# A change to a kernel

A Trainium2 kernel in raw Bass. Each change is traced through the code before it is run; then its result is given, and at the end why.

## The inputs

The reference program's inputs, by name, type and shape:

~~~text
x: float32 [16, 256, 256]
ctx_1024: float32 [16, 256, 256]
L0_attn_Wqkv: float32 [256, 768]
L0_attn_Wproj: float32 [256, 256]
L0_attn_lambda_q1: float32 [128]
L0_attn_lambda_k1: float32 [128]
L0_attn_lambda_q2: float32 [128]
L0_attn_lambda_k2: float32 [128]
L0_xattn_w_q: float32 [256, 256]
L0_xattn_w_k: float32 [256, 256]
L0_xattn_w_v: float32 [256, 256]
L0_xattn_w_o: float32 [256, 256]
L0_xattn_b_o: float32 [256]
L0_ffn_sg_w: float32 [512, 256]
L0_ffn_su_w: float32 [512, 256]
L0_ffn_sd_w: float32 [256, 512]
L0_ffn_router_w: float32 [8, 256]
L0_ffn_routing_bias: float32 [8]
L0_ffn_wg: float32 [8, 512, 256]
L0_ffn_wu: float32 [8, 512, 256]
L0_ffn_wd: float32 [8, 256, 512]
L1_attn_in_proj_w: float32 [1288, 256]
L1_attn_conv_w: float32 [768, 1, 4]
L1_attn_conv_b: float32 [768]
L1_attn_norm_w: float32 [512]
L1_attn_out_proj_w: float32 [256, 512]
L1_attn_dt_bias: float32 [8]
L1_attn_A_log: float32 [8]
L1_attn_D_param: float32 [8]
L1_xattn_Wq: float32 [256, 256]
L1_xattn_bq: float32 [256]
L1_xattn_Wk: float32 [256, 256]
L1_xattn_bk: float32 [256]
L1_xattn_Wv: float32 [256, 256]
L1_xattn_bv: float32 [256]
L1_xattn_Wo: float32 [256, 256]
L1_xattn_bo: float32 [256]
L1_ffn_wi_w: float32 [1024, 256]
L1_ffn_wo_w: float32 [256, 1024]
L1_ffn_lora_As: float32 [8, 16, 256]
L1_ffn_lora_Bs: float32 [8, 1024, 16]
L1_ffn_top_k_indices: int32 [2]
L1_ffn_top_k_values: float32 [2]
~~~

## The kernel

This version passes the check below. Parts that the changes do not touch are left out, as marked.

~~~python
import math
from contextlib import ExitStack
import numpy as np
import concourse.bass as bass
import concourse.mybir as mybir
from concourse.alu_op_type import AluOpType as ALU
ACT = mybir.ActivationFunctionType
AX = mybir.AxisListType
F32 = mybir.dt.float32
F32R = mybir.dt.float32r
BF16 = mybir.dt.bfloat16
I32 = mybir.dt.int32
U32 = mybir.dt.uint32
P = 128
B = 16
# ... lines 16 to 23 left out
class Step:
    def __init__(self, j, c, count=B):
        self.j, self.c, self.count = j, c, count
    def at(self, d=0):
        return self.j * 2 + (self.c + d)
    def nth(self, d=0):
        return self.j + (self.c + d) // 2
    def parity(self, d=0):
        return (self.c + d) % 2
    def has(self, d):
        return not isinstance(self.j, int) or 0 <= self.at(d) < self.count
    def done(self, d=0):
        if isinstance(self.j, int):
# ... lines 37 to 56 left out
    def sb(self, name, shape, dt=F32):
        return self.stack.enter_context(self.nc.sbuf_tensor(f"{self.stage}_{name}", shape, dt))
# ... lines 59 to 81 left out
class RowNorm:
    def __init__(self, m, x_in, x_out, y_done):
# ... lines 84 to 89 left out
        self.gate, self.var_eps, self.rstd = m.sb("gate", [P, 1]), m.sb("var_eps", [P, QT]), m.sb("rstd", [P, QT])
# ... lines 91 to 107 left out
    def residual(self, dve, st, d, banks, row_scale=None):
# ... lines 109 to 113 left out
        for q in range(QT):
            if row_scale is None:
                last = dve.tensor_tensor(self.r[:, q, :], banks[q], self.x_res[p][:, q, :], ALU.add)
            else:
                last = dve.scalar_tensor_tensor(self.r[:, q, :], banks[q], row_scale[:, q:q + 1],
                                                self.x_res[p][:, q, :], ALU.mult, ALU.add)
# ... lines 120 to 124 left out
        dve.memset(self.gate[:], 0.0)
# ... lines 126 to 128 left out
        dve.tensor_scalar(self.var_eps[:], self.mv[:, :, 1], EPS, None, ALU.add).then_inc(self.eps_ready, 1)
# ... lines 130 to 144 left out
def cross_attention(nc, stage, x_in, x_out, ctx_t, weights, biases, bias_cols, consts, causal):
# ... lines 146 to 151 left out
    with ExitStack() as stack:
# ... lines 153 to 187 left out
        gate = m.sb("gate", [P, 1])
# ... lines 189 to 443 left out
        def _(act):
# ... lines 445 to 467 left out
            def load_row(st, d, tile):
                p = st.parity(d)
                act.wait_ge(maxT_kept, st.at(d) * 2 + tile + 1)
                for ab in range(2):
                    at = ab * HALF + TERMS
                    row = q_stack[p][at:at + 1, tile * 4:(tile + 1) * 4, :].bitcast(F32)
                    act.dma_start(row.rearrange("o c (q t) -> o (c q) t", q=QT),
# ... lines 475 to 540 left out
        def _(dve):
# ... lines 542 to 572 left out
            def norm_rows(st):
# ... lines 574 to 578 left out
                dve.tensor_tensor(r[:].rearrange("p q d -> p (q d)"), misc[:],
                                  x_res[p][:].rearrange("p q d -> p (q d)"), ALU.add).then_inc(r_ready, 1)
# ... lines 581 to 584 left out
                dve.memset(gate[:], 0.0)
# ... lines 586 to 588 left out
                dve.tensor_scalar(var_eps[:], mv[:, :, 1], EPS, None, ALU.add).then_inc(eps_ready, 1)
# ... lines 590 to 612 left out
        def _(pool):
# ... lines 614 to 619 left out
            zero = pool.to_reg(0.0) if causal else None
# ... lines 621 to 629 left out
            def mask_probs(st, i):
# ... lines 631 to 633 left out
                pool.affine_select(diagonal, diagonal, [[0, 2], [0, 2], [1, P]], ALU.is_ge, zero, base=0,
# ... lines 635 to 645 left out
            def pad_v(st):
# ... lines 647 to 650 left out
                for par in range(2):
                    for k in range(QT):
                        src, bias = (z.rearrange("p (h a e) -> p h a e", a=2, e=HD)[:, :, par, :]
                                     for z in (v_full[:, k, :], bvo[:, 0, :]))
                        last = pool.tensor_tensor(v_pad[p][:, k, :, par, par, :], src, bias, ALU.add)
# ... lines 656 to 660 left out
            def body(st):
                for i in range(PAIRS):
# ... lines 663 to 675 left out
                    if i == 5 and st.has(-1):
                        p = st.parity(-1)
                        pool.wait_ge(res_loaded[p], (st.nth(-1) + 1) * 16)
                        for q in range(QT):
                            last = pool.tensor_tensor(x_res[p][:, q, :], x_res[p][:, q, :], bvo[:, 1, :], ALU.add)
# ... lines 681 to 686 left out
def self_attention(nc, stage, x_in, x_out, weights, w_out, lambdas, coef_parts, lambda_init, consts, aside):
# ... lines 688 to 693 left out
    with ExitStack() as stack:
# ... lines 695 to 740 left out
        gate = m.sb("gate", [P, 1])
# ... lines 742 to 1128 left out
        def _(dve):
# ... lines 1130 to 1133 left out
            dve.tensor_reduce(lam_sum[:], lam_mul[:], AX.X, ALU.add).then_inc(lam_step, 1)
# ... lines 1135 to 1141 left out
            dve.tensor_scalar(lam[:, 1:2], lam[:, 0:1], lambda_init, None, ALU.add).then_inc(lam_step, 1)
            dve.wait_ge(lam_step, 4)
            dve.scalar_tensor_tensor(coef[:], parts[:, 1:2], lam[:, 1:2], parts[:, 0:1],
                                     ALU.mult, ALU.add).then_inc(lam_step, 1)
# ... lines 1146 to 1172 left out
            def norm_rows(st):
# ... lines 1174 to 1178 left out
                dve.tensor_tensor(r[:].rearrange("p q d -> p (q d)"), misc[:],
                                  x_res[p][:].rearrange("p q d -> p (q d)"), ALU.add).then_inc(r_ready, 1)
# ... lines 1181 to 1184 left out
                dve.memset(gate[:], 0.0)
# ... lines 1186 to 1188 left out
                dve.tensor_scalar(var_eps[:], mv[:, :, 1], EPS, None, ALU.add).then_inc(eps_ready, 1)
# ... lines 1190 to 1217 left out
        def _(pool):
# ... lines 1219 to 1223 left out
            zero = pool.to_reg(0.0)
            def mask_probs(st, d, i):
# ... lines 1226 to 1228 left out
                pool.affine_select(diagonal, diagonal, [[0, 2], [0, 2], [1, P]], ALU.is_ge, zero, base=0,
# ... lines 1230 to 1240 left out
            def pad_v(st):
# ... lines 1242 to 1245 left out
                for par in range(2):
                    zeros = v_pad[p][:, :, par, 1 - par, :]
                    pool.tensor_tensor(v_pad[p][:, :, par, par, :], v_nat[:], zeros,
                                       ALU.add).then_inc(v_padded, 1)
# ... lines 1250 to 1265 left out
            def split_q(st, part):
                pool.wait_ge(qhi_ready, 2 * st.done(3) - 1 + part)
                at = slice(2 * part, 2 * part + 2)
                pool.tensor_tensor(q_split[:, 1, :, at, :], q_full[:, :, at, :], q_split[:, 0, :, at, :].bitcast(F32),
                                   ALU.subtract).then_inc(qlo_ready, 1)
            def body(st):
                for i in range(PAIRS):
                    d, pair = now(st, i)
                    if st.has(d):
                        mask_probs(st, d, pair)
                    if i in (0, 4, 8, 12) and st.has(0):
                        part_o(st, 0, i // 4)
                    if i in (6, 8) and st.has(3):
                        split_q(st, i // 2 - 3)
                    if i == 4 and st.has(-1):
                        pool.wait_ge(eps_ready, st.done(-1))
                        pool.tensor_tensor(rstd[:], var_eps[:], neg_half[:], ALU.pow).then_inc(rstd_ready, 1)
                    if i == 10 and st.has(2):
                        pad_v(st)
                    if i in (1, 9) and st.has(1):
                        sort_q(st, 1 + i // 4)
                    if i == 15 and st.has(2):
                        sort_k(st)
                    if i == 11 and st.has(3):
                        pool.wait_ge(khi_ready, st.done(3))
                        pool.tensor_tensor(k_split[:, 1, :], k_full[:], k_split[:, 0, :].bitcast(F32),
                                           ALU.subtract).then_inc(klo_ready, 1)
            run(pool, body)
NE, TOP, FF = 8, 2, 512
TILE = 256
TQ = TILE // P
SHARED = B * S // TILE
ROUTED = B * S * TOP // TILE + NE - 1
ALL_TILES = ROUTED + SHARED
DEPTH = B * S // TILE
def mixture_of_experts(nc, stage, x_tiles, x_out, prefilled, swdge, router, router_bias, experts_in, experts_out,
                       tables, consts):
    NT = B * QT
    slot0 = SHARED * TILE
    y_tiles = nc.dram_tensor(f"{stage}_y_tiles", (ALL_TILES * TILE, D), F32, kind="Internal").ap()
    with ExitStack() as outer:
        keep = Memory(nc, outer, stage + "k")
        slot = [keep.sb(f"slot{k}", [P, NT], U32) for k in range(TOP)]
        weight = [keep.sb(f"weight{k}", [P, NT]) for k in range(TOP)]
        x_in = x_tiles[0:slot0, :]
        expert_tiles(nc, stage + "e", x_in, x_tiles, y_tiles, slot, weight, router, router_bias, experts_in,
                     experts_out, tables, consts, prefilled, swdge[0:2], swdge[2:4], swdge[4])
        combine(nc, stage + "c", x_in, x_out, y_tiles, slot, weight, swdge[5:8])
def expert_tiles(nc, stage, x_in, x_tiles, y_tiles, slot, weight, router, router_bias, experts_in, experts_out,
                 tables, consts, prefilled, in_loaded, out_loaded, scattered):
    NT = B * QT
    WT = FF // P
    PAIRS = WT // 2
    WIN, WOUT = 2 * KT * FF, WT * D
    GROUP = 4
    SCANS = B
    with ExitStack() as stack:
        m = Memory(nc, stack, stage)
        x_tok = m.sb("x_tok", [P, NT, D])
        ident = m.sb("ident", [P, P])
        rw = m.sb("rw", [P, KT, NE])
        bias = m.sb("bias", [P, NE])
        table = m.sb("table", [P, 4 * P])
        before, ones = table[:, 0:P], table[:, P:2 * P]
        falling = table[:, 2 * P:2 * P + NE]
        steps = table[:, 2 * P + NE:2 * P + NE + DEPTH]
        tile_no = table[:, 2 * P + NE + DEPTH:2 * P + NE + DEPTH + ROUTED]
        part_no = table[:, 3 * P:3 * P + 1]
        scan = [m.sb(f"scan{i}", [P, KT, S]) for i in range(2)]
        full = lambda name: m.sb(name, [P, NT, NE])
        logit, mag, low, e_mag, e_low, den, prob = (full(n) for n in ("logit", "mag", "low", "e_mag", "e_low",
                                                                       "den", "prob"))
        hit, key, rest, both, mine, place = (full(n) for n in ("hit", "key", "rest", "both", "mine", "place"))
        sel = [full(f"sel{k}") for k in range(TOP)]
        total = [full(f"total{i}") for i in range(2)]
        own = full("own")
        top = [m.sb(f"top{k}", [P, NT]) for k in range(TOP)]
        slot_f = m.sb("slot_f", [P, NT])
        pick, den2, rden = m.sb("pick", [P, NT]), m.sb("den2", [P, NT]), m.sb("rden", [P, NT])
        over = m.sb("over", [P, NE, DEPTH])
# ... lines 1346 to 1355 stand in the diff
        in_lo = [m.sb(f"in_lo{i}", [P, WIN], F32R) for i in range(2)]
        out_hi = [m.sb(f"out_hi{i}", [P, WOUT], F32R) for i in range(2)]
        out_lo = [m.sb(f"out_lo{i}", [P, WOUT], F32R) for i in range(2)]
        x_t = [m.sb(f"x_t{i}", [P, TQ, D]) for i in range(2)]
        x_hi = [m.sb(f"x_hi{i}", [P, KT, TILE], F32R) for i in range(2)]
        x_lo = [m.sb(f"x_lo{i}", [P, KT, TILE], F32R) for i in range(2)]
        silu = [m.sb(f"silu{i}", [P, 2 * TILE]) for i in range(PAIRS)]
        h = [m.sb(f"h{i}", [P, 2 * TILE]) for i in range(PAIRS)]
        h_hi = [[m.sb(f"h_hi{i}{f}", [P, 2, TILE], F32R) for f in range(PAIRS)] for i in range(2)]
        h_lo = [[m.sb(f"h_lo{i}{f}", [P, 2, TILE], F32R) for f in range(PAIRS)] for i in range(2)]
        y = [m.sb(f"y{i}", [P, TQ, D]) for i in range(2)]
        xT_ps = m.ps("xT_ps")
        g_ps = [m.ps(f"g_ps{i}") for i in range(PAIRS)]
        u_ps = [m.ps(f"u_ps{i}") for i in range(PAIRS)]
        y_ps = [m.ps(f"y_ps{i}") for i in range(2)]
        route_ps = m.ps("route_ps")
        logit_ps, prefix_ps = route_ps[:, 0:NT * NE], route_ps[:, NT * NE:2 * NT * NE]
        total_ps = logit_ps
        loaded, raw_loaded = m.sem("loaded"), m.sem("raw_loaded")
        x_there = m.sems("x_there", B // GROUP)
        scan_done, scan_kept, logit_done = m.sem("scan_done"), m.sem("scan_kept"), m.sem("logit_done")
        logit_ready, mag_ready, exp_ready = m.sem("logit_ready"), m.sem("mag_ready"), m.sem("exp_ready")
        low_ready = m.sem("low_ready")
        both_ready, prefix_done, step_done = m.sem("both_ready"), m.sem("prefix_done"), m.sem("step_done")
        slot_ready, zero_set = m.sem("slot_ready"), m.sem("zero_set")
        gate_set = m.sem("gate_set")
        row_ready, rows_named = m.sem("row_ready"), m.sem("rows_named")
        inhi_ready = m.sem("inhi_ready")
        inlo_ready = m.sem("inlo_ready")
        outhi_ready, outlo_ready = m.sem("outhi_ready"), m.sem("outlo_ready")
        x_loaded, stored = m.sems("x_loaded"), m.sems("stored")
        xT_done, xhi_ready, xlo_ready = m.sem("xT_done"), m.sem("xhi_ready"), m.sem("xlo_ready")
        gu_done, silu_ready, h_ready = m.sem("gu_done"), m.sem("silu_ready"), m.sem("h_ready")
        hhi_ready, hlo_ready, down_done = m.sem("hhi_ready"), m.sem("hlo_ready"), m.sem("down_done")
        y_kept = m.sem("y_kept")
        x_rows = x_tiles.rearrange("(i q p) d -> i p q d", q=TQ, p=P)
        y_rows = y_tiles.rearrange("(i q p) d -> i p q d", q=TQ, p=P)
        run = lambda eng, body: batches(eng, body, -1, ALL_TILES + 1, SHARED + 3, 4, ALL_TILES)
        block = m.block()
        def shared(st, d=0):
            return isinstance(st.j, int) and st.at(d) < SHARED
        def sets(st, d=0):
            n = st.at(d) - SHARED + 2
            return min(max(n, 1), ROUTED + 1) if isinstance(st.j, int) else n
        def turn(st, d=0):
            return st.nth(d) - SHARED // 2 + 1
        def buffer(st, d=0):
            return 0 if shared(st, d) else 1 - st.parity(d)
        def fresh(st, d=0):
            return st.has(d) and not shared(st, d)
        def gate_cols(t, k, f):
            return t[:, k * FF + f * P:k * FF + (f + 1) * P]
        def up_cols(t, k, f):
            return t[:, (KT + k) * FF + f * P:(KT + k) * FF + (f + 1) * P]
        @block.sync
        def _(sp):
            for dst, src in ((ident[:], consts["ident"]), (rw[:], router), (bias[:], router_bias.partition_broadcast(P)),
                             (table[:], tables)):
                sp.dma_start(dst, src).then_inc(loaded, 16)
            xs = x_in.rearrange("(g q p) d -> g p q d", q=GROUP * QT, p=P)
            for g in range(B // GROUP):
                sp.dma_start(x_tok[:, g * GROUP * QT:(g + 1) * GROUP * QT, :], xs[g]).then_inc(x_there[g], 16)
                if g == 0:
                    sp.dma_start(in_raw[0][:], experts_in[0:P, :]).then_inc(raw_loaded, 16)
                    sp.dma_start(out_raw[0][:], experts_out[0:P, :]).then_inc(raw_loaded, 16)
            def body(st):
                if fresh(st, 2):
                    if fresh(st):
                        sp.wait_ge(xT_done, st.done(0))
                    elif st.at(2) == SHARED:
                        sp.wait_ge(scattered, TOP * NT * 16)
                    n = st.parity(2)
                    sp.dma_start(x_t[n][:], x_rows[st.at(2)]).then_inc(x_loaded[n], 16)
                if st.has(-2):
                    p = st.parity(0)
                    sp.wait_ge(y_kept, st.done(-2))
                    sp.dma_start(y_rows[st.at(-2)], y[p][:]).then_inc(stored[p], 16)
            run(sp, body)
            for p in range(2):
                sp.wait_ge(stored[p], (ALL_TILES + 1 - p) // 2 * 16)
        @block.tensor
        def _(pe):
# ... lines 1438 to 1465 left out
            def transpose_x(st):
                p = st.parity(1)
                if shared(st, 1):
                    source = x_tok[:, QT * st.at(1):QT * st.at(1) + QT, :]
                else:
                    pe.wait_ge(x_loaded[p], turn(st, 1) * 16)
# ... lines 1472 to 1479 left out
            def expand(st, f):
                p, w, n = st.parity(0), buffer(st), st.at(0) * PAIRS + f
                if f == 0:
                    pe.wait_ge(xhi_ready, st.done(0))
                    pe.wait_ge(xlo_ready, st.done(0))
                    pe.wait_ge(inlo_ready, sets(st))
# ... lines 1486 to 1496 left out
            def contract(st, f):
                p, w, n = st.parity(-1), buffer(st, -1), st.at(-1) * PAIRS + f
                pe.wait_ge(hhi_ready, n + 1)
                pe.wait_ge(hlo_ready, n + 1)
                if f == 0:
                    pe.wait_ge(outlo_ready, sets(st, -1))
# ... lines 1503 to 1513 left out
            def body(st):
                for f in range(PAIRS):
# ... lines 1516 to 1519 left out
                    if f == 0 and shared(st) and st.at(0) == 1:
# ... lines 1521 to 1525 left out
        def _(act):
            for b in range(SCANS):
# ... lines 1528 to 1532 left out
                if b == 7:
                    act.wait_ge(raw_loaded, 32)
                    nc.scalar.activation(in_hi[0][:], in_raw[0][:], ACT.Identity).then_inc(inhi_ready, 1)
# ... lines 1536 to 1544 left out
            def split_in(st):
                p = buffer(st, 1)
                act.wait_ge(in_loaded[p], 16 * turn(st, 1))
                act.wait_ge(gu_done, 2 * PAIRS * st.done(-1))
                nc.scalar.activation(in_hi[p][:], in_raw[p][:], ACT.Identity).then_inc(inhi_ready, 1)
            def split_out(st):
                p = buffer(st)
                act.wait_ge(out_loaded[p], 16 * turn(st))
                act.wait_ge(down_done, PAIRS * st.done(-2))
                nc.scalar.activation(out_hi[p][:], out_raw[p][:], ACT.Identity).then_inc(outhi_ready, 1)
            def body(st):
                p = st.parity(0)
                for f in range(PAIRS):
                    if f == 0 and fresh(st, 1):
# ... lines 1559 to 1567 left out
                    if f == 1 and fresh(st):
# ... lines 1569 to 1578 left out
                        nc.scalar.activation(h_hi[p][f][:].rearrange("p j s -> p (j s)"), h[f][:],
                                             ACT.Identity).then_inc(hhi_ready, 1)
            run(act, body)
        @block.vector
        def _(dve):
            steps_done = [0]
            def then(instruction):
                instruction.then_inc(step_done, 1)
                steps_done[0] += 1
                dve.wait_ge(step_done, steps_done[0])
            by_token = lambda t: t[:].unsqueeze(2).broadcast_to([P, NT, NE])
            by_expert = lambda ap: ap.unsqueeze(1).broadcast_to([P, NT, NE])
            doubled = lambda n: [1 << i for i in range(n.bit_length() - 1)]
            def score_experts():
                dve.wait_ge(logit_done, SCANS)
                dve.tensor_tensor(logit[:], logit_ps.rearrange("p (c e) -> p c e", e=NE),
                                  by_expert(bias[:]), ALU.add).then_inc(logit_ready, 1)
                dve.wait_ge(logit_ready, 1)
                dve.tensor_scalar(low[:], logit[:], 0.0, None, ALU.min).then_inc(low_ready, 1)
                dve.wait_ge(exp_ready, 2)
                then(dve.tensor_scalar(den[:], e_mag[:], 1.0, None, ALU.add))
                then(dve.reciprocal(mag[:], den[:]))
                then(dve.tensor_tensor(prob[:], e_low[:], mag[:], ALU.mult))
            def choose(k):
                if k:
                    then(dve.scalar_tensor_tensor(rest[:], sel[0][:], -2.0, prob[:], ALU.mult, ALU.add))
                source = (prob, rest)[k]
                then(dve.tensor_reduce(top[k][:], source[:], AX.X, ALU.max))
                then(dve.tensor_tensor(hit[:], source[:], by_token(top[k]), ALU.is_equal))
                then(dve.tensor_tensor(key[:], hit[:], by_expert(falling), ALU.mult))
                then(dve.tensor_reduce(pick[:], key[:], AX.X, ALU.max))
                then(dve.tensor_tensor(sel[k][:], key[:], by_token(pick), ALU.is_equal))
                if k == TOP - 1:
                    dve.tensor_tensor(both[:], sel[0][:], sel[1][:], ALU.add).then_inc(both_ready, 1)
            def weigh():
                then(dve.tensor_tensor(den2[:], top[0][:], top[1][:], ALU.add))
                then(dve.reciprocal(rden[:], den2[:]))
                for k in range(TOP):
                    then(dve.tensor_tensor(weight[k][:], top[k][:], rden[:], ALU.mult))
            def sum_before(src, shift):
                dst = total[0] if src is not total[0] else total[1]
                dve.tensor_copy(dst[:, 0:shift, :], src[:, 0:shift, :]).then_inc(step_done, 1)
                steps_done[0] += 1
                then(dve.tensor_tensor(dst[:, shift:, :], src[:, shift:, :], src[:, 0:NT - shift, :], ALU.add))
                return dst
            def count_chunks():
                dve.wait_ge(prefix_done, 1)
                then(dve.tensor_copy(own[:].rearrange("p c e -> p (c e)"), total_ps))
                src = own
                for shift in doubled(NT):
                    src = sum_before(src, shift)
                return src
            def start_experts(src):
                chosen = src[:, NT - 1, :]
                then(dve.tensor_tensor(over[:], chosen.unsqueeze(2).broadcast_to([P, NE, DEPTH]),
                                       steps.unsqueeze(1).broadcast_to([P, NE, DEPTH]), ALU.is_gt))
                then(dve.tensor_reduce(tiles[:], over[:], AX.X, ALU.add))
                end = tiles
                for shift in doubled(NE):
                    dst = ends[0] if end is not ends[0] else ends[1]
                    dve.tensor_copy(dst[:, 0:shift], end[:, 0:shift]).then_inc(step_done, 1)
                    steps_done[0] += 1
                    then(dve.tensor_tensor(dst[:, shift:], end[:, shift:], end[:, 0:NE - shift], ALU.add))
                    end = dst
                then(dve.tensor_tensor(start[:], end[:], tiles[:], ALU.subtract))
                then(dve.tensor_scalar(start[:], start[:], float(TILE), float(SHARED * TILE), ALU.mult, ALU.add))
                return end
            def place_choices(src):
                then(dve.tensor_tensor(place[:], src[:], own[:], ALU.subtract))
                then(dve.tensor_tensor(place[:], place[:], by_expert(start[:]), ALU.add))
                then(dve.tensor_tensor(place[:], place[:], prefix_ps.rearrange("p (c e) -> p c e", e=NE), ALU.add))
                for k in range(TOP):
                    then(dve.tensor_tensor(mine[:], sel[k][:], place[:], ALU.mult))
                    then(dve.tensor_reduce(slot_f[:], mine[:], AX.X, ALU.add))
                    dve.tensor_copy(slot[k][:], slot_f[:]).then_inc(slot_ready, 1)
                    dve.wait_ge(slot_ready, k + 1)
            def name_tiles(end):
                then(dve.tensor_tensor(past[:], end[:].unsqueeze(1).broadcast_to([P, ROUTED, NE]),
                                       tile_no.unsqueeze(2).broadcast_to([P, ROUTED, NE]), ALU.is_le))
                then(dve.tensor_reduce(count[:], past[:], AX.X, ALU.add))
                then(dve.memset(tile_expert[:], 0.0))
                then(dve.tensor_scalar(tile_expert[:, SHARED:ALL_TILES], count[:], float(NE - 1), 1.0,
                                       ALU.min, ALU.add))
                dve.tensor_scalar(tile_row[:], tile_expert[:], float(P), part_no,
                                  ALU.mult, ALU.add).then_inc(rows_named, 1)
            def lower_in(p, n):
                dve.wait_ge(inhi_ready, n)
                dve.tensor_tensor(in_lo[p][:], in_raw[p][:], in_hi[p][:].bitcast(F32),
                                  ALU.subtract).then_inc(inlo_ready, 1)
            def lower_out(p, n):
                dve.wait_ge(outhi_ready, n)
                dve.tensor_tensor(out_lo[p][:], out_raw[p][:], out_hi[p][:].bitcast(F32),
                                  ALU.subtract).then_inc(outlo_ready, 1)
            dve.wait_ge(loaded, 4 * 16)
            lower_in(0, 1)
            lower_out(0, 1)
            found = {}
            def route(t, f):
                if (t, f) == (0, 0):
                    choose(0)
                if (t, f) == (0, 1):
                    choose(1)
                if (t, f) == (1, 0):
                    weigh()
                if (t, f) == (1, 1):
                    found["sums"] = count_chunks()
                if (t, f) == (2, 0):
                    found["end"] = start_experts(found["sums"])
                if (t, f) == (2, 1):
                    place_choices(found["sums"])
                if (t, f) == (3, 0):
                    name_tiles(found["end"])
            def body(st):
                p = st.parity(0)
                if fresh(st, 1):
                    lower_in(buffer(st, 1), sets(st, 1))
                for f in range(PAIRS):
                    if f == 1 and st.has(1):
                        dve.wait_ge(xhi_ready, st.done(1))
                        if st.has(-1):
                            dve.wait_ge(gu_done, 2 * PAIRS * st.done(-1))
                        dve.tensor_tensor(x_lo[1 - p][:].rearrange("p k s -> p (k s)"), xT_ps[:],
                                          x_hi[1 - p][:].bitcast(F32).rearrange("p k s -> p (k s)"),
                                          ALU.subtract).then_inc(xlo_ready, 1)
                        if not st.has(0):
                            score_experts()
                    if st.has(0):
                        n = st.at(0) * PAIRS + f
                        dve.wait_ge(gu_done, 2 * n + 2)
                        dve.wait_ge(silu_ready, n + 1)
                        if st.has(-1):
                            dve.wait_ge(hhi_ready, n - 1)
                            dve.wait_ge(hlo_ready, n - 1)
                        dve.tensor_tensor(h[f][:], u_ps[f][:], silu[f][:], ALU.mult).then_inc(h_ready, 1)
                    if f == 0 and st.has(-2):
                        dve.wait_ge(down_done, PAIRS * st.done(-2))
                        if st.has(-4):
                            dve.wait_ge(stored[p], st.nth(-2) * 16)
                        dve.tensor_copy(y[p][:].rearrange("p q d -> p (q d)"), y_ps[p][:]).then_inc(y_kept, 1)
                    if f == 1 and fresh(st):
                        lower_out(buffer(st), sets(st))
                    if shared(st) and st.has(0):
                        route(st.at(0), f)
            run(dve, body)
        @block.gpsimd
        def _(pool):
            pool.memset(zero[:], 0).then_inc(zero_set, 1)
            pool.wait_ge(zero_set, 1)
            pool.wait_ge(prefilled, B * 16)
            FIRST, POINTS = 3, 6
            def scatter(n):
                k, c = n % TOP, n // TOP
                pool.indirect_dma_start(x_tiles, bass.IndirectOffsetOnAxis(ap=slot[k][:, c:c + 1], axis=0),
                                        x_tok[:, c, :], None).then_inc(scattered, 16)
            def scatter_between(t, f):
                steps = ((gu_done, 2 * (t * PAIRS + f) + 1), (gu_done, 2 * (t * PAIRS + f) + 2),
                         (down_done, (t - 1) * PAIRS + f + 1))
                for i, (done, value) in enumerate(steps):
                    n = (t - FIRST) * POINTS + 3 * f + i
                    if 0 <= n < TOP * NT:
                        if n == 0:
                            pool.wait_ge(slot_ready, TOP)
# ... lines 1741 to 1770 stand in the diff
                if fresh(st, 2) or fresh(st, 1):
                    fetch(st)
                for f in range(PAIRS):
                    if st.has(0):
                        n = st.at(0) * PAIRS + f
                        pool.wait_ge(hhi_ready, n + 1)
                        pool.tensor_tensor(h_lo[p][f][:].rearrange("p j s -> p (j s)"), h[f][:],
                                           h_hi[p][f][:].bitcast(F32).rearrange("p j s -> p (j s)"),
                                           ALU.subtract).then_inc(hlo_ready, 1)
                    if shared(st) and st.has(0):
                        scatter_between(st.at(0), f)
            run(pool, body)
def combine(nc, stage, x_in, x_out, y_tiles, slot, weight, routed_loaded):
    with ExitStack() as stack:
        m = Memory(nc, stack, stage)
        y_shared = [m.sb(f"y_shared{i}", [P, QT, D]) for i in range(2)]
        y_routed = [m.sb(f"y_routed{i}", [P, TOP, QT, D]) for i in range(3)]
        part = m.sb("part", [P, TOP, QT, D])
        sh_loaded = m.sems("sh_loaded")
        part_ready, sum_ready = m.sem("part_ready"), m.sem("sum_ready")
        norm = RowNorm(m, x_in, x_out, sum_ready)
        block = m.block()
        @block.sync
        def _(sp):
            for b in range(-1, B + 1):
                st = Step(0, b)
                if st.has(1):
                    p, r0 = st.parity(1), (b + 1) * S
                    norm.load(sp, st, 1)
                    if st.has(-1):
                        sp.wait_ge(part_ready, 4 * st.done(-1))
                    sp.dma_start(y_shared[p][:], y_tiles[r0:r0 + S, :].rearrange("(q p) d -> p q d", p=P)
                                 ).then_inc(sh_loaded[p], 16)
                if st.has(-1):
                    norm.store(sp, st, -1)
            norm.all_stored(sp)
        @block.gpsimd
        def _(pool):
            norm.constants(pool)
            for b in range(-1, B + 1):
                st = Step(0, b)
                if st.has(1):
                    p = (b + 1) % 3
                    if st.has(-2):
                        pool.wait_ge(sum_ready, st.done(-2))
                    for k in range(TOP):
                        for q in range(QT):
                            c = (b + 1) * QT + q
                            pool.indirect_dma_start(y_routed[p][:, k, q, :], None, y_tiles,
                                                    bass.IndirectOffsetOnAxis(ap=slot[k][:, c:c + 1], axis=0)
                                                    ).then_inc(routed_loaded[p], 16)
                if st.has(-1):
                    norm.inverse_root(pool, st, -1)
        @block.vector
        def _(dve):
            for b in range(B):
                st = Step(0, b)
                p, n = st.parity(0), st.done(0)
                dve.wait_ge(sh_loaded[p], (st.nth(0) + 1) * 16)
                dve.wait_ge(routed_loaded[b % 3], (b // 3 + 1) * TOP * QT * 16)
                for k in range(TOP):
                    if k:
                        dve.wait_ge(part_ready, 4 * (n - 1) + 2)
                    elif b:
                        dve.wait_ge(norm.r_ready, n - 1)
                    for q in range(QT):
                        c = b * QT + q
                        before = y_shared[p][:, q, :] if k == 0 else part[:, 0, q, :]
                        last = dve.scalar_tensor_tensor(part[:, k, q, :], y_routed[b % 3][:, k, q, :],
                                                        weight[k][:, c:c + 1], before, ALU.mult, ALU.add)
                        last.then_inc(part_ready, 1)
                dve.wait_ge(part_ready, 4 * n)
                dve.memset(norm.gate[:], 0.0).then_inc(sum_ready, 1)
                if b:
                    norm.finish(dve, st, -1)
                norm.residual(dve, st, 0, [part[:, 1, q, :] for q in range(QT)])
            norm.finish(dve, Step(0, B), -1)
def state_space(nc, stage, x_in, x_out, w_in, conv_w, conv_b, norm_w, w_out, dt_bias, a_log, d_cols, tri, consts):
    N_IN, NH, HP, FT = 1288, 8, 64, 4
    INNER = FT * P
    DT0 = N_IN - NH
    UNITS = 6
    with ExitStack() as stack:
# ... lines 1854 to 1865 left out
        after, one_r = m.sb("after", [P, P], F32R), m.sb("one_r", [P, P], F32R)
# ... lines 1867 to 2156 left out
        def _(dve):
# ... lines 2158 to 2169 left out
            def taps(st, u):
                n, first = st.at(1), (4, 0, 2)[u]
                dve.wait_ge(tap_ready, 3 * n + u + 1)
                for back in range(1, 4):
                    if back > 1:
                        dve.wait_ge(last_tap, 6 * n + 2 * u + back - 1)
                    for j in range(2):
                        last = dve.scalar_tensor_tensor(
                            conv[u][:, j, back:S], in_ps[u % 2][:, j * S:(j + 1) * S - back],
                            cw[:, first + j, 3 - back:4 - back], conv[u][:, j, back:S], ALU.mult, ALU.add)
# ... lines 2180 to 2191 left out
            def body(st):
# ... lines 2193 to 2211 left out
                for u in range(3):
# ... lines 2213 to 2218 left out
                    if u == 2 and st.has(-1):
                        dve.wait_ge(ssq_done, st.done(-1))
                        dve.tensor_scalar(ms[:], g_ps[:, 0:QT], 1.0 / INNER, EPS, ALU.mult,
                                          ALU.add).then_inc(ms_ready, 1)
                if nxt:
# ... lines 2224 to 2226 left out
                    dve.tensor_tensor(v[:], in_ps[1][:, 0:QT * NH].rearrange("p (q h) -> p q h", h=NH),
                                      bias[:].unsqueeze(1).broadcast_to([P, QT, NH]),
                                      ALU.add).then_inc(v_ready, 1)
# ... lines 2230 to 2232 left out
                if nxt:
                    dve.wait_ge(ln_ready, nn)
                    dve.wait_ge(v_ready, nn)
                    dve.scalar_tensor_tensor(dt[:], v[:], 0.0, ln_v[:], ALU.max, ALU.add).then_inc(dt_ready, 1)
# ... lines 2237 to 2254 left out
                if now:
                    for b in range(2):
                        dve.wait_ge(ssm_done, 2 * st.at(0) + b + 1)
                        for j in range(2):
                            f = 2 * b + j
                            last = dve.scalar_tensor_tensor(yd[:, f, :], xs[p][:, f, :], dcol[:, f:f + 1],
                                                            y_ps[b][:, j * S:(j + 1) * S], ALU.mult, ALU.add)
# ... lines 2262 to 2315 left out
def lora_feed_forward(nc, stage, x_in, x_out, wi, wo, lora_a, lora_b, top_idx, top_val, expert_of_row, rank_of_row,
# ... lines 2317 to 2322 left out
    with ExitStack() as stack:
# ... lines 2324 to 2543 left out
        def _(dve):
# ... lines 2545 to 2554 left out
            def merge(n):
                d, cols = block_of(n)
                dve.wait_ge(lora_done, n + 1)
                dve.tensor_tensor(merged[:, d, cols], z_ps[n][:], w_in[:, d, cols], ALU.add).then_inc(merged_ready, 1)
# ... lines 2559 to 2579 left out
            def body(st):
                for f in range(PAIRS):
# ... lines 2582 to 2594 left out
                    if st.has(0):
# ... lines 2596 to 2603 left out
                        dve.scalar_tensor_tensor(g_full[f % 2][:], z0[f % 2][:], val[:, 0:1], z1[f % 2][:],
                                                 ALU.mult, ALU.add).then_inc(g_ready, 1)
# ... lines 2606 to 2627 left out
def decoder(nc, a, out):
    rows = B * S
    mid = [nc.dram_tensor(f"mid{i}", (rows, D), F32, kind="Internal").ap() for i in range(4)]
    x_tiles = nc.dram_tensor("x_tiles", (ALL_TILES * TILE, D), F32, kind="Internal").ap()
    with ExitStack() as stack:
# ... lines 2633 to 2635 left out
        slots = x_tiles[SHARED * TILE:, :].rearrange("(b r) d -> b (r d)", b=B).rearrange("b (p c) -> b p c", p=P)
# ... lines 2637 to 2641 left out
        mixture_of_experts(nc, "moe", x_tiles, mid[1], slots_filled, swdge, a["router"], a["router_bias"],
                           a["experts_in"], a["experts_out"], a["moe_tables"], a)
# ... lines 2644 to 2648 left out
def layout(inputs):
# ... lines 2650 to 2654 left out
    def expert(*parts):
        return np.concatenate([kmajor(w.T).reshape(P, -1) for w in parts], axis=1)
# ... lines 2657 to 2665 left out
    a["ones"] = np.broadcast_to(np.repeat(np.eye(2), HD, axis=1), (P, 2, 2 * HD)).astype(np.float32)
# ... lines 2667 to 2692 left out
    a["experts_in"] = np.concatenate([expert(g["L0_ffn_sg_w"], g["L0_ffn_su_w"])]
# ... lines 2694 to 2730 left out
~~~

## The check

Each version is built for the chip and then run in the instruction-level simulator with its race detector on. The run must end, and the outputs must be finite and agree with the reference within bounds. A version can fail by a data race, a semaphore race, a deadlock, NaN or inf, wrong values, a read of memory that it has not written, or a refusal by the build. The simulator fills memory that was never written with NaN and refuses most reads of bytes that still belong to an earlier tile.

## Change 1, to the kernel above

~~~diff
--- before.py
+++ after.py
@@ -1346,10 +1346,10 @@
         ends = [m.sb(f"ends{i}", [P, NE]) for i in range(2)]
         tiles, start = m.sb("tiles", [P, NE]), m.sb("start", [P, NE])
         past, count = m.sb("past", [P, ROUTED, NE]), m.sb("count", [P, ROUTED])
-        tile_expert = m.sb("tile_expert", [P, ALL_TILES])
-        row = [m.sb(f"row{i}", [P, 1], U32) for i in range(2)]
-        tile_row, zero = m.sb("tile_row", [P, ALL_TILES], U32), m.sb("zero", [P, 1], U32)
-        gate = m.sb("gate", [P, 1], U32)
+        tile_expert = m.sb("tile_expert", [P, ALL_TILES + 1])
+        row = [m.sb(f"row{i}", [P, 2], U32) for i in range(2)]
+        tile_row, zero = m.sb("tile_row", [P, ALL_TILES + 1], U32), m.sb("zero", [P, 2], U32)
+        gate = m.sb("gate", [P, 2], U32)
         in_raw = [m.sb(f"in_raw{i}", [P, WIN]) for i in range(2)]
         out_raw = [m.sb(f"out_raw{i}", [P, WOUT]) for i in range(2)]
         in_hi = [m.sb(f"in_hi{i}", [P, WIN], F32R) for i in range(2)]
@@ -1741,30 +1741,34 @@
                         pool.wait_ge(done, value)
                         scatter(n)
             def fetch(st):
+                p, picks = st.parity(0), st.at(0) - SHARED + 2
+                if not shared(st) or picks > 0:
+                    pool.wait_ge(row_ready, picks)
+                else:
+                    pool.wait_ge(rows_named, 1)
+                if fresh(st):
+                    pool.wait_ge(in_loaded[buffer(st)], 16 * turn(st))
+                if fresh(st, -1):
+                    pool.wait_ge(out_loaded[buffer(st, -1)], 16 * turn(st, -1))
+                pool.tensor_tensor(row[p][:], tile_row[:, bass.ds(st.at(1), 2)], zero[:],
+                                   ALU.add).then_inc(row_ready, 1)
+                pool.wait_ge(row_ready, picks + 1)
+                if not shared(st) or picks > 0:
+                    pool.wait_ge(gate_set, picks)
                 if fresh(st, 2):
-                    n = st.parity(2)
-                    if isinstance(st.j, int) and st.at(2) == SHARED:
-                        pool.wait_ge(rows_named, 1)
-                    if fresh(st):
-                        pool.wait_ge(out_loaded[buffer(st)], 16 * turn(st))
                     pool.wait_ge(inlo_ready, sets(st))
-                    pool.tensor_tensor(row[n][:], tile_row[:, bass.ds(st.at(2), 1)], zero[:],
-                                       ALU.add).then_inc(row_ready, 1)
-                    pool.wait_ge(row_ready, sets(st, 2) - 1)
                 if fresh(st, 1):
                     pool.wait_ge(outlo_ready, sets(st, -1))
-                gates = st.at(0) - SHARED + 2
-                if not shared(st) or gates > 0:
-                    pool.wait_ge(gate_set, gates)
                 pool.tensor_tensor(gate[:], zero[:], zero[:], ALU.add).then_inc(gate_set, 1)
                 if fresh(st, 2):
-                    pool.indirect_dma_start(in_raw[buffer(st, 2)][:], None, experts_in,
-                                            bass.IndirectOffsetOnAxis(ap=row[st.parity(2)][:], axis=0)
-                                            ).then_inc(in_loaded[buffer(st, 2)], 16)
+                    n = buffer(st, 2)
+                    pool.indirect_dma_start(in_raw[n][:], None, experts_in,
+                                            bass.IndirectOffsetOnAxis(ap=row[p][:, 1:2], axis=0)
+                                            ).then_inc(in_loaded[n], 16)
                 if fresh(st, 1):
                     n = buffer(st, 1)
                     pool.indirect_dma_start(out_raw[n][:], None, experts_out,
-                                            bass.IndirectOffsetOnAxis(ap=row[st.parity(1)][:], axis=0)
+                                            bass.IndirectOffsetOnAxis(ap=row[p][:, 0:1], axis=0)
                                             ).then_inc(out_loaded[n], 16)
             def body(st):
                 p = st.parity(0)
~~~

### Trace

1. The diff, hunk by hunk.
- Hunk 1: `tile_expert` and `tile_row` grow to `[P, ALL_TILES + 1]`; `row[i]`, `zero` and `gate` grow to `[P, 2]` U32.
- Hunk 2, top: `fetch` makes a two-column pick on every call, into `row[st.parity(0)]`, from `tile_row[:, bass.ds(st.at(1), 2)]`. New waits on `row_ready`, `rows_named`, `in_loaded`, `out_loaded`.
- Hunk 2, middle: the `gate_set` wait moves up; the `inlo_ready` wait moves from before the pick to before the `gate` instruction.
- Hunk 2, bottom: the gathers take their offsets from `row[p][:, 1:2]` (into `in_raw`) and `row[p][:, 0:1]` (into `out_raw`).

2. Numbers. `B = 16`, `TILE = 256`. `x_tok[:, QT * st.at(1):...]` is one tile and `TQ = 2`, so QT = 2 and S = 256. Then SHARED = 16, ROUTED = 32 + 7 = 39, ALL_TILES = 55. With t = `st.at(0)`, `fetch` runs when tile t+2 or t+1 is routed and exists: t = 14 to 53. `batches` is left out. Its arguments `-1, ALL_TILES + 1, SHARED + 3, 4` suggest a dynamic middle from t = 18 with at least four static steps at the end; inside it `has` is always true.

3. Are the new columns written? `then(dve.memset(tile_expert[:], 0.0))` covers all 56 columns. `tensor_scalar(tile_row[:], tile_expert[:], float(P), part_no, ...)` writes all 56 and increments `rows_named`. At t = 53 the pick reads columns 54 and 55; column 55 exists and holds `part_no`. `pool.memset(zero[:], 0)` covers both columns, with `wait_ge(zero_set, 1)` after it. At t = 14, `shared(st)` is true and picks = 0, so the else branch waits `rows_named >= 1` before the first read of columns 15 and 16. Every byte the pick reads has a writer ahead of it.

4. Indices. The pick at t puts `tile_row[t+1]` in column 0 and `tile_row[t+2]` in column 1. The `in_raw` gather for tile t+2 uses column 1, and the `out_raw` gather for tile t+1 uses column 0. Before the change, `row[parity(1)]` held the pick from step t-1, which was `tile_row[t+1]`, the same value. Column 0 at t = 14 and column 1 at t = 53 are read by no gather.

5. `row_ready`. There is now one increment per call, and picks = t − 14.
- t = 14: increment to 1, then `wait_ge(row_ready, 1)`.
- t = 15: waits 1, increments to 2, waits 2.
- t = 30: waits 16, increments to 17, waits 17.
- t = 53: waits 39, increments to 40, waits 40.

Only Pool increments it, and each increment is followed by a wait for exactly its own value before the gathers. The Trainium skill, GPSIMD Engine Reference, warns that consecutive Pool instructions are no barrier between Q7 cores and need a wait on the producer's semaphore; `wait_ge(row_ready, picks + 1)` is that wait.

6. `gate_set`. The count `picks` equals the old `gates`. t = 14 has no wait and increments to 1; t = 15 waits 1; t = 53 waits 39. The write-after-write on `gate` is still ordered by that wait.

7. Is `row[p]` overwritten while a gather still reads it? `row[p]` was last written at t−2. Its readers there were the `in_raw` gather for tile t and the `out_raw` gather for tile t−1. The new waits are `in_loaded[buffer(st)] >= 16 * turn(st)` and `out_loaded[buffer(st, -1)] >= 16 * turn(st, -1)`. For tile n, turn = n//2 − 7 and buffer = 1 − n%2.
- t = 16: tile 16's gather was issued at t = 14 on `in_loaded[1]`, wait 16. `fresh(st, -1)` is false, and t = 14 issued no `out_raw` gather.
- t = 17: tile 17, `in_loaded[0] >= 16`, issued at t = 15. Tile 16, `out_loaded[1] >= 16`, issued at t = 15.
- t = 18: tile 18, `in_loaded[1] >= 32`; tile 17, `out_loaded[0] >= 16`, issued at t = 16.
- t = 53: tile 53, `in_loaded[0] >= 304`, the 19th odd tile from 17; tile 52, `out_loaded[1] >= 304`, the 19th even tile from 16.

At each wait the next gather on that semaphore is not yet issued. Tile t+2's `in_raw` gather and tile t+1's `out_raw` gather come later in this same call. The awaited value is therefore the full issued count. All awaited gathers were issued two steps back, so these waits can be met.

8. Is `in_raw` or `out_raw` overwritten early? `in_raw[buffer(st, 2)]` last held tile t. `lower_in` increments `inlo_ready` to `sets` of tile t after reading it, and after `wait_ge(inhi_ready, n)`, which covers ACT's read. `wait_ge(inlo_ready, sets(st))` still stands before the gather. At t = 15 the gather writes `in_raw[0]`, the shared expert, and sets = min(max(1, 1), 40) = 1, the first `lower_in(0, 1)`. `wait_ge(outlo_ready, sets(st, -1))` is unchanged under `fresh(st, 1)`. Both write-after-read edges hold.

9. The removed wait, `out_loaded[buffer(st)] >= 16 * turn(st)`. It guarded `row[parity(2)]` against tile t's `out_raw` gather. That gather, issued at t−1, now reads `row[1−p]`, which is not written until t+1, where `fresh(st, -1)` waits for it. Does the removal let two gathers share a semaphore in flight? The Trainium skill, DMA: Bandwidth & Descriptors, says two in-flight DMAs on one semaphore can satisfy a wait early. Tile t+1's gather shares `out_loaded` with tile t−1's, which Pool has just waited on. ACT's `wait_ge(out_loaded[p], 16 * turn)` for tile t−1 precedes `outhi_ready`, then `outlo_ready`, which Pool waits on before issuing. The same chain runs through `inhi_ready` and `inlo_ready` for `in_loaded`. No wait can be met by a later increment.

10. Cycles. Pool at t waits on `inlo_ready` for tile t (DVE step t−1) and `outlo_ready` for tile t−1 (DVE step t−1, f = 1), as before. The new waits depend only on Pool's own earlier picks and DMAs and on `rows_named` from DVE step 3. No new cycle forms.

11. Operands. The pick is a U32 add on SBUF with shapes `[P, 2]` on all three operands. The dynamic slice reaches at most start 54, length 2, inside 56 columns, which is what the extra column provides. The offset operands `row[p][:, 1:2]` and `row[p][:, 0:1]` are `[P, 1]` U32 column slices at 4-byte offsets, the same form as `slot[k][:, c:c + 1]`. `p = st.parity(0)` depends only on `c`, so it indexes the list in the dynamic loop. SBUF growth is 24 bytes per partition.

12. Weighing. No fault follows from the printed lines. The riskiest new access is the rewrite of `row[p]` on every step while gathers from t−2 may still read their offsets. It is closed by `pool.wait_ge(in_loaded[buffer(st)], 16 * turn(st))` and `pool.wait_ge(out_loaded[buffer(st, -1)], 16 * turn(st, -1))`. The residual risk lies in the unprinted loop bounds of `batches`. The version is expected to pass.

Verdict before the run: it passes the check (chance of passing: 88 in 100).

### Result

The version passed the check. It also gave the right result on a Trainium2 chip.

## Why change 1 passed

A near version read memory that it had not written, or went out of bounds:

~~~text
RuntimeError: Attempt to read data for sbuf tensor moee_tile_row (id: 164) accessed memory that's potentially conflicting with
  - cross_stacks0 (line 58, 
~~~

From that version to this one:

~~~diff
--- before.py
+++ after.py
@@ -1347,5 +1347,5 @@
         tiles, start = m.sb("tiles", [P, NE]), m.sb("start", [P, NE])
         past, count = m.sb("past", [P, ROUTED, NE]), m.sb("count", [P, ROUTED])
-        tile_expert = m.sb("tile_expert", [P, ALL_TILES])
+        tile_expert = m.sb("tile_expert", [P, ALL_TILES + 1])
         row = [m.sb(f"row{i}", [P, 2], U32) for i in range(2)]
         tile_row, zero = m.sb("tile_row", [P, ALL_TILES + 1], U32), m.sb("zero", [P, 2], U32)
@@ -1660,5 +1660,5 @@
                 then(dve.tensor_scalar(tile_expert[:, SHARED:ALL_TILES], count[:], float(NE - 1), 1.0,
                                        ALU.min, ALU.add))
-                dve.tensor_scalar(tile_row[:, 0:ALL_TILES], tile_expert[:], float(P), part_no,
+                dve.tensor_scalar(tile_row[:], tile_expert[:], float(P), part_no,
                                   ALU.mult, ALU.add).then_inc(rows_named, 1)
             def lower_in(p, n):
~~~

The change could most easily have broken at the last pick. `pool.tensor_tensor(row[p][:], tile_row[:, bass.ds(st.at(1), 2)], zero[:], ALU.add)` always reads two columns. With S = 256 inferred from the shapes, ALL_TILES is 55. The last `fetch`, at t = 53, starts at column 54 and also reads column 55, the column that `ALL_TILES + 1` adds.

The deciding rule comes from the message and the check: most reads of bytes that this tensor never wrote, and that an earlier tensor held, are refused, a read like this pick's among them, whether or not the value is used. No gather uses column 55.

Three lines keep it right: `tile_expert = m.sb("tile_expert", [P, ALL_TILES + 1])`, `dve.memset(tile_expert[:], 0.0)` and `dve.tensor_scalar(tile_row[:], tile_expert[:], float(P), part_no, ...)`. Together they write all 56 columns before `rows_named` rises.

The near version wrote only `tile_row[:, 0:ALL_TILES]`, columns 0 to 54. Its message names a read of `moee_tile_row` conflicting with `cross_stacks0`. It does not name the reading instruction, but the pick is the only printed reader of `tile_row`, so it is likely the pick at t = 53. On a chip that stale word would likely reach only the unused `row[p][:, 1:2]` (not run).

The rewrite of `row[p]` is ordered by the new `in_loaded` and `out_loaded` waits; the race detector reported nothing.

The trace in hindsight. Step 3 decided it: it found that the pick at t = 53 reads column 55 and named the memset and the full-width `tensor_scalar` as its writers, which is where the near version failed. Step 12 ranked the rewrite of `row[p]` as riskier; step 7 closes that with correct counts (304 = 19 × 16).

Step 2 rested on left-out lines: QT = 2 and S = 256 were inferred, and the static and dynamic split of `batches` was a guess. The pass does not confirm those values or that split; it shows only that no pick was refused, so none ran out of the table or read a column still held by an earlier tensor. It also settles step 11, since the build accepted the column slices of `row[p]` as offsets.

To carry over. When a table is padded by a column so that a wider sliding read stays in bounds on the last trip, check that the instruction filling the table, and its source, also cover the pad column. Where an earlier tensor held those bytes, the simulator refuses most such reads even when no later instruction uses the value.
